# Rescheduled start-up of the three-layer interaction kernel: split weight loads, padded SBUF layouts, shorter Q lag, moved constant

A Trainium2 kernel in raw Bass, reviewed for correctness before it was run.

## The reference

~~~python
import numpy as np
import jax
import jax.numpy as jnp
def _softmax(x, axis=-1):
    return jax.nn.softmax(x, axis=axis)
def _gelu(x):
    return jax.nn.gelu(x, approximate=True)
def _silu(x):
    return jax.nn.silu(x)
def _sigmoid(x):
    return jax.nn.sigmoid(x)
def _layernorm(x, axis=-1, eps=1e-05):
    m = jnp.mean(x, axis=axis, keepdims=True)
    v = jnp.var(x, axis=axis, keepdims=True)
    return (x - m) / jnp.sqrt(v + eps)
def _scatter_add(tgt, idx, src, axis=0):
    return tgt.at[idx].add(src)
def _segment_sum(src, seg, n):
    return jax.ops.segment_sum(src, seg, n)
kernel_name = 'mk_rec_standalone_d1_rec_r8_704400'
def setup_inputs(seed: int=0):
    np.random.seed(seed)
    _w = jnp.asarray
    def _rec_inputs():
        import jax
        import jax.numpy as jnp
        _rk = jax.random.key(seed)
        r_inputs = -0.00103678 + 1.00048 * jax.random.normal(jax.random.fold_in(_rk, 1), (512, 40, 16), jnp.float32)
        return r_inputs
    r_inputs = _rec_inputs()
    def _L0_rec_setup():
        import jax, jax.numpy as jnp
        import numpy as np
        B, M, D = (256, 40, 16)
        UNITS = [100, 100, 100]
        W_SCALE = 0.05
        key = jax.random.key(seed)
        ks = jax.random.split(key, 6)
        inputs = jax.random.normal(ks[0], (B, M, D), dtype=jnp.float32)
        W0 = jax.random.normal(ks[1], (M, M, UNITS[0]), dtype=jnp.float32) * W_SCALE
        W1 = jax.random.normal(ks[2], (M, UNITS[0], UNITS[1]), dtype=jnp.float32) * W_SCALE
        W2 = jax.random.normal(ks[3], (M, UNITS[1], UNITS[2]), dtype=jnp.float32) * W_SCALE
        b0 = jnp.zeros((UNITS[0],), dtype=jnp.float32)
        b1 = jnp.zeros((UNITS[1],), dtype=jnp.float32)
        b2 = jnp.zeros((UNITS[2],), dtype=jnp.float32)
        lin_w = jax.random.normal(ks[4], (sum(UNITS), 1), dtype=jnp.float32) * W_SCALE
        lin_b = jnp.zeros((1,), dtype=jnp.float32)
        return {'inputs': inputs, 'W0': W0, 'W1': W1, 'W2': W2, 'b0': b0, 'b1': b1, 'b2': b2, 'lin_w': lin_w, 'lin_b': lin_b}
    _L0_rec_all = _L0_rec_setup()
    _L0_rec_in = {k: v for k, v in _L0_rec_all.items() if k in ('W0', 'W1', 'W2', 'b0', 'b1', 'b2', 'lin_w', 'lin_b')}
    del _L0_rec_all
    return {'r_inputs': r_inputs, 'L0_rec_W0': _L0_rec_in['W0'], 'L0_rec_W1': _L0_rec_in['W1'], 'L0_rec_W2': _L0_rec_in['W2'], 'L0_rec_b0': _L0_rec_in['b0'], 'L0_rec_b1': _L0_rec_in['b1'], 'L0_rec_b2': _L0_rec_in['b2'], 'L0_rec_lin_w': _L0_rec_in['lin_w'], 'L0_rec_lin_b': _L0_rec_in['lin_b']}
def reference(r_inputs, L0_rec_W0, L0_rec_W1, L0_rec_W2, L0_rec_b0, L0_rec_b1, L0_rec_b2, L0_rec_lin_w, L0_rec_lin_b):
    import jax
    import jax.numpy as jnp
    def _L0_rec_ref(inputs, W0, W1, W2, b0, b1, b2, lin_w, lin_b):
        import jax, jax.numpy as jnp
        import numpy as np
        B, M, D = (256, 40, 16)
        UNITS = [100, 100, 100]
        W_SCALE = 0.05
        Ws = [W0, W1, W2]
        bs = [b0, b1, b2]
        base = inputs
        curr = base
        logit = []
        for Wk, bk in zip(Ws, bs):
            z = jnp.einsum('bid,bjd->bdij', base, curr)
            curr = jnp.einsum('bdij,ijh->bhd', z, Wk) + bk[None, :, None]
            logit.append(curr)
        pooled = jnp.sum(jnp.concatenate(logit, axis=1), axis=-1)
        out = pooled @ lin_w + lin_b
        return out
    y = _L0_rec_ref(r_inputs, L0_rec_W0, L0_rec_W1, L0_rec_W2, L0_rec_b0, L0_rec_b1, L0_rec_b2, L0_rec_lin_w, L0_rec_lin_b)
    return y
_drawn_inputs = setup_inputs
def setup_inputs(seed=0):
    import zlib
    import numpy as np
    out = dict(_drawn_inputs(seed))
    spreads = {'L0_rec_b0': (0.0, 0.1), 'L0_rec_b1': (0.0, 0.292), 'L0_rec_b2': (0.0, 0.294)}
    factors = {}
    for name, (base, spread) in spreads.items():
        noise = np.random.default_rng([zlib.crc32(name.encode()), seed]).standard_normal(out[name].shape)
        drawn = base * np.exp(spread * noise) if base else spread * noise
        out[name] = jnp.asarray(drawn.astype(out[name].dtype))
    for name, factor in factors.items():
        out[name] = (out[name] * factor).astype(out[name].dtype)
    return out
~~~

## The kernel before

This version passed the check below.

~~~python
from contextlib import ExitStack
import concourse.bass as bass
from concourse import mybir
B, M, D = 512, 40, 16
H = 100
F = M + 1
J = H + 1
T = 3
C = (F // 2 + 1) // T
P = F + 1
K = T * P
U = D // 2
N = 2 * B
NCH = U * C
SLOTS = 2 * C
LAG = 11
BODY = 2 * C
PRODUCT_AT = 20
VP = 4
VK = M // VP
QT = 32
CONST_ROW = M // 4
GI = 5
LOWER = F // 2 + 1
UPPER = F - LOWER
NG = 5
GROUP_AT = [2 * GI * g for g in range(NG)] + [F]
W1_CUTS = (0, 1, 2, 3, NG)
DR = 64
LEFT = 2 * (C - 1)
RIGHT = P + T - 1 + C - 1 - F
DW = LEFT + F + RIGHT
DS = 6
WC_CUTS = (0, 1, 3, C)
WQ_CUTS = (0, 2, C)
GATHER = [(side, t, piece) for piece in range(len(WQ_CUTS) - 1) for t in range(T) for side in range(2)]
LOW_AT = 64
SW = 128 + C - 1
WARM = 6
E_AT = 0
Z_AT = E_AT + DR
ROW_AT = Z_AT + 2 * QT - 1
HOT_AT = ROW_AT + J
B2_AT = HOT_AT + QT
LB_AT = B2_AT + 1
SEL_AT = LB_AT + 1
SMALL = SEL_AT + SW
def build(nc, xa, xw, w0_pairs, w1x, w2h, small, out):
    fp32, f32r = mybir.dt.float32, mybir.dt.float32r
    ALU, ACT = mybir.AluOpType, mybir.ActivationFunctionType
    with ExitStack() as ctx:
        def sb(name, shape, dt=fp32):
            return ctx.enter_context(nc.sbuf_tensor(name, shape, dt))
        def sem(name):
            return ctx.enter_context(nc.semaphore(name))
        z_high = sb("z_high", [128, SLOTS, N], f32r)
        z_low = sb("z_low", [128, SLOTS, N], f32r)
        xb_z = sb("xb_z", [128, C, N])
        x_a = sb("x_a", [128, 2, N])
        wc_high = sb("wc_high", [128, C * J], f32r)
        wc_low = sb("wc_low", [128, C * J], f32r)
        wq_high = sb("wq_high", [128, C * J], f32r)
        wq_low = sb("wq_low", [128, C * J], f32r)
        pair_sb = sb("pair_sb", [128, 2, C * J])
        w2_d = sb("w2_d", [128, M * J])
        w1_post = sb("w1_post", [112, F * J])
        small_sb = sb("small_sb", [128, SMALL])
        select_r = sb("select_r", [K, SW], f32r)
        v_rows = sb("v_rows", [128, J])
        v_sb = sb("v_sb", [J, DR])
        const_sb = sb("const_sb", [1, 1])
        ones = sb("ones", [J, 1])
        warm_sb = sb("warm_sb", [128, B], mybir.dt.bfloat16)
        acc = sb("acc", [J, N])
        out_sb = sb("out_sb", [1, B])
        spread = small_sb[:, E_AT:E_AT + DR]
        lw3 = small_sb[0:H, Z_AT + QT - 1:Z_AT + QT]
        lw2_row = small_sb[0:H, ROW_AT:ROW_AT + J]
        lw2_hot = small_sb[0:H, HOT_AT:HOT_AT + QT]
        b2 = small_sb[0:H, B2_AT:B2_AT + 1]
        linb = small_sb[0:1, LB_AT:LB_AT + 1]
        select_sb = small_sb[0:K, SEL_AT:SEL_AT + SW]
        x_split = z_high[:, SLOTS - 1, :]
        c1_sb = [w1_post[0:J, i * N:(i + 1) * N] for i in range(2)]
        prod = w1_post[0:J, 2 * N:3 * N]
        c1_ps = [ctx.enter_context(nc.psum_tensor(f"c1_ps{i}", [128, N], fp32)) for i in range(2)]
        q_ps = [ctx.enter_context(nc.psum_tensor(f"q_ps{i}", [128, N], fp32)) for i in range(2)]
        sel_ps = (q_ps[0], c1_ps[1])
        warm_ps = q_ps[1][:, 0:B]
        v_ps = q_ps[1][:, 0:J]
        vt_ps = q_ps[1][0:J, B:B + DR]
        const_ps = q_ps[1][0:1, N - 1:N]
        d_ps = [q_ps[1][:, i * B:i * B + GI * J] for i in range(2)]
        out_ps = c1_ps[0][0:1, 0:B]
        d_dram = nc.dram_tensor("d_dram", [DR, DW * J], fp32, kind="Internal")
        xb_loaded = [sem(f"xb_loaded{c}") for c in range(C)]
        xa_loaded = [sem(f"xa_loaded{i}") for i in range(2)]
        w0_loaded = sem("w0_loaded")
        w1_loaded = [sem(f"w1_loaded{i}") for i in range(len(W1_CUTS) - 1)]
        w2_loaded = [sem(f"w2_loaded{i}") for i in range(VP)]
        small_loaded, selected = sem("small_loaded"), sem("selected")
        d_stored = sem("d_stored")
        dpair_loaded = [sem(f"dpair_loaded{i}") for i in range(len(WQ_CUTS) - 1)]
        out_stored = sem("out_stored")
        v_multiplied, v_rows_copied = sem("v_multiplied"), sem("v_rows_copied")
        v_turned, v_copied = sem("v_turned"), sem("v_copied")
        const_done = sem("const_done")
        const_copied, select_rounded = sem("const_copied"), sem("select_rounded")
        dgroup_done, dgroup_copied = sem("dgroup_done"), sem("dgroup_copied")
        wc_sums, wc_highs, wc_ready = sem("wc_sums"), sem("wc_highs"), sem("wc_ready")
        wq_sums, wq_highs, wq_ready = sem("wq_sums"), sem("wq_highs"), sem("wq_ready")
        filled, equals_cleared = sem("filled"), sem("equals_cleared")
        z_done, high_done, low_done = sem("z_done"), sem("high_done"), sem("low_done")
        c1_done, c1_psum_free, c1_copied = sem("c1_done"), sem("c1_psum_free"), sem("c1_copied")
        z_slots_free, q_psum_free = sem("z_slots_free"), sem("q_psum_free")
        xa_high, xa_split = sem("xa_high"), sem("xa_split")
        acc_done = sem("acc_done")
        last_q_done = sem("last_q_done")
        last_done, total_done, out_ready = sem("last_done"), sem("total_done"), sem("out_ready")
        block = ctx.enter_context(nc.Block())
        @block.sync
        def _(sp):
            def load_xa(u, par):
                sp.dma_start(x_a[:, par, :], xa[:, bass.ds(u * N, N)]).then_inc(xa_loaded[par], 16)
            def load_xb(u, c):
                sp.dma_start(xb_z[:, c, :], xw[c:c + 128, bass.ds(u * N, N)]).then_inc(xb_loaded[c], 16)
            def load_w0():
                sp.dma_start(pair_sb[:, :, :], w0_pairs).then_inc(w0_loaded, 16)
            def load_w2(i):
                cols = slice(i * VK * J, (i + 1) * VK * J)
                sp.dma_start(w2_d[0:112, cols], w2h[:, cols]).then_inc(w2_loaded[i], 16)
            def load_w1(i):
                cols = slice(GROUP_AT[W1_CUTS[i]] * J, GROUP_AT[W1_CUTS[i + 1]] * J)
                sp.dma_start(w1_post[:, cols], w1x[:, cols]).then_inc(w1_loaded[i], 16)
            def store_d(upper, column, first, n, rows=(0, DR)):
                r0, r1 = rows
                sp.dma_start(d_dram[r0:r1, column * J:(column + n) * J],
                             w2_d[DR * upper + r0:DR * upper + r1, first * J:(first + n) * J]).then_inc(d_stored, 16)
            def gather_d(side, t, piece):
                c0 = max(WQ_CUTS[piece], 1 if side == 1 and t == 0 else 0)
                c1 = WQ_CUTS[piece + 1]
                a, b = LEFT - (C - 1) * t, LEFT + t + c0
                row, column, c_step = (a, b, 1) if side == 0 else (b, a, DW)
                src = bass.AP(tensor=d_dram, offset=(row * DW + column) * J,
                              ap=[[(DW + 1) * J, P], [c_step * J, c1 - c0], [1, J]])
                sp.dma_start(pair_sb[P * t:P * (t + 1), side, c0 * J:c1 * J].rearrange("p (c j) -> p c j", j=J), src
                             ).then_inc(dpair_loaded[piece], 16)
            sp.dma_start(small_sb[:, :], small).then_inc(small_loaded, 16)
            load_xa(0, 0)
            load_xb(0, 0)
            load_w0()
            for i in range(VP):
                load_w2(i)
            for i in range(len(W1_CUTS) - 1):
                load_w1(i)
            load_xa(1, 1)
            for c in range(2):
                sp.wait_ge(low_done, c + 1)
                load_xb(1, c)
            sp.wait_ge(dgroup_copied, 2)
            store_d(0, LEFT + F, 0, RIGHT, (32, DR))
            sp.wait_ge(dgroup_copied, 4)
            store_d(1, LEFT + LOWER, 0, UPPER)
            store_d(1, 0, UPPER - LEFT, LEFT, (0, 32))
            store_d(0, LEFT, 0, 2 * GI)
            store_d(0, LEFT + 2 * GI, 2 * GI, 2 * GI)
            sp.wait_ge(dgroup_copied, NG)
            store_d(0, LEFT + 4 * GI, 4 * GI, LOWER - 4 * GI)
            sp.wait_ge(low_done, 3)
            load_xb(1, 2)
            sp.wait_ge(equals_cleared, 1)
            sp.wait_ge(d_stored, 16 * DS)
            for side, t, piece in GATHER:
                gather_d(side, t, piece)
            for c in range(3, C):
                sp.wait_ge(low_done, c + 1)
                load_xb(1, c)
            with sp.Fori(0, U // 2 - 1) as it:
                for par in range(2):
                    u = it * 2 + (2 + par)
                    sp.wait_ge(z_done, (it * 2 + (1 + par)) * C)
                    load_xa(u, par)
                    for c in range(C):
                        sp.wait_ge(low_done, (it * 2 + (1 + par)) * C + (c + 1))
                        load_xb(u, c)
            sp.wait_ge(out_ready, 1)
            sp.dma_start(out, out_sb[:, :]).then_inc(out_stored, 16)
            sp.wait_ge(out_stored, 16)
        @block.vector
        def _(dve):
            def form(it, m):
                u, c = divmod(m, C)
                dve.wait_ge(xa_loaded[u % 2], it * 16 + 16 * (u // 2 + 1))
                if 0 < m < C:
                    dve.wait_ge(selected, m)
                    x_b = sel_ps[m % 2][0:K, :]
                else:
                    dve.wait_ge(xb_loaded[c], it * 32 + 16 * (u if c > 0 else u + 1))
                    x_b = xb_z[0:K, c, :]
                nc.vector.tensor_tensor(xb_z[0:K, c, :], x_a[0:K, u % 2, :], x_b, ALU.mult).then_inc(z_done, 1)
            def split(it, m):
                c = m % C
                dve.wait_ge(high_done, it * BODY + (m + 1))
                dve.wait_ge(z_slots_free, it * BODY + (m + 1))
                nc.vector.tensor_tensor(z_low[0:K, m % SLOTS, :], xb_z[0:K, c, :],
                                        z_high[0:K, m % SLOTS, :].bitcast(fp32), ALU.subtract).then_inc(low_done, 1)
            def product(it, u):
                dve.wait_ge(z_slots_free, it * BODY + (SLOTS + C * (u + 1)))
                dve.wait_ge(c1_copied, it * 2 + (u + 1))
                dve.wait_ge(acc_done, it * 2 + (u + 1))
                nc.vector.tensor_tensor(prod, q_ps[u % 2][0:J, :], c1_sb[u % 2], ALU.mult).then_inc(q_psum_free, 1)
                dve.wait_ge(q_psum_free, it * 2 + (u + 3))
                nc.vector.tensor_tensor(acc[:, :], acc[:, :], prod, ALU.add).then_inc(acc_done, 1)
            def last_product(cols):
                nc.vector.tensor_tensor(prod[:, cols], q_ps[1][0:J, cols], c1_sb[1][:, cols],
                                        ALU.mult).then_inc(last_done, 1)
            def products(it, m0):
                for m in range(m0, m0 + BODY):
                    form(it, m)
                    if m >= PRODUCT_AT and (m - PRODUCT_AT) % C == 0:
                        product(it, (m - PRODUCT_AT) // C)
                    if m > 0:
                        split(it, m - 1)
            dve.wait_ge(xa_high, 1)
            nc.vector.tensor_tensor(x_split[LOW_AT:K], x_a[LOW_AT:K, 0, :], x_split[LOW_AT:K].bitcast(fp32),
                                    ALU.subtract).then_inc(xa_split, 1)
            products(0, 0)
            with dve.Fori(0, NCH // BODY - 1) as it:
                products(it, BODY)
            split(0, NCH - 1)
            product(0, U - 2)
            dve.wait_ge(acc_done, U)
            nc.vector.tensor_tensor(acc[:, 0:B], acc[:, 0:B], acc[:, B:N], ALU.add).then_inc(acc_done, 1)
            dve.wait_ge(c1_copied, U)
            dve.wait_ge(last_q_done, 1)
            last_product(slice(0, B))
            dve.wait_ge(last_done, 1)
            dve.wait_ge(acc_done, U + 1)
            nc.vector.tensor_tensor(acc[:, 0:B], acc[:, 0:B], prod[:, 0:B], ALU.add).then_inc(acc_done, 1)
            dve.wait_ge(last_q_done, 2)
            last_product(slice(B, B + B // 2))
            last_product(slice(B + B // 2, N))
        @block.scalar
        def _(act):
            def round_high(it, m):
                act.wait_ge(z_done, it * BODY + (m + 1))
                act.wait_ge(z_slots_free, it * BODY + (m + 1))
                nc.scalar.activation(z_high[0:K, m % SLOTS, :], xb_z[0:K, m % C, :], ACT.Copy).then_inc(high_done, 1)
            def copy_c1(it, u):
                act.wait_ge(c1_done, it * 2 + (u + 1))
                if u >= 1:
                    act.wait_ge(q_psum_free, it * 2 + (u + 1))
                nc.scalar.activation(c1_sb[u % 2], c1_ps[u % 2][0:J, :], ACT.Copy).then_inc(c1_copied, 1)
                act.wait_ge(c1_copied, it * 2 + (u + 1))
                act.sem_inc(c1_psum_free, 1)
            def copy_d(g):
                rows, n = (2 * DR, GI * J) if g < NG - 1 else (DR, J)
                act.wait_ge(dgroup_done, g + 1)
                nc.scalar.activation(w2_d[0:rows, g * GI * J:g * GI * J + n], d_ps[g % 2][0:rows, 0:n],
                                     ACT.Copy).then_inc(dgroup_copied, 1)
            act.wait_ge(small_loaded, 16)
            nc.scalar.activation(select_r[:, :], select_sb, ACT.Copy).then_inc(select_rounded, 1)
            act.wait_ge(const_done, 1)
            nc.scalar.activation(const_sb[:, :], const_ps, ACT.Identity, bias=linb,
                                 scale=float(D)).then_inc(const_copied, 1)
            act.wait_ge(xa_loaded[0], 16)
            nc.scalar.activation(x_split[0:K], x_a[0:K, 0, :], ACT.Copy).then_inc(xa_high, 1)
            for m in range(3):
                round_high(0, m)
            act.wait_ge(v_multiplied, 1)
            nc.scalar.activation(v_rows[:, :], v_ps, ACT.Copy).then_inc(v_rows_copied, 1)
            act.wait_ge(v_turned, 1)
            nc.scalar.activation(v_sb[:, :], vt_ps, ACT.Copy).then_inc(v_copied, 1)
            round_high(0, 3)
            copy_d(0)
            copy_d(1)
            round_high(0, 4)
            copy_d(2)
            copy_d(3)
            copy_d(4)
            act.wait_ge(dgroup_copied, NG)
            for m in range(5, BODY):
                if m == C:
                    act.wait_ge(z_done, C)
                    act.sem_inc(q_psum_free, 2)
                    act.sem_inc(c1_psum_free, 2)
                if m == PRODUCT_AT - 10:
                    copy_c1(0, 0)
                round_high(0, m)
            with act.Fori(0, NCH // BODY - 1) as it:
                for m in range(BODY, 2 * BODY):
                    if (m - PRODUCT_AT + 10) % C == 0:
                        copy_c1(it, (m - PRODUCT_AT + 10) // C)
                    round_high(it, m)
            copy_c1(0, U - 1)
            act.wait_ge(total_done, 1)
            nc.scalar.activation(out_sb[:, :], out_ps, ACT.Identity, bias=const_sb[0:1, 0:1]).then_inc(out_ready, 1)
        @block.gpsimd
        def _(pool):
            nc.gpsimd.memset(ones[:, :], 1.0)
            nc.gpsimd.memset(warm_sb[:, :], 0.0).then_inc(filled, 1)
            nc.gpsimd.memset(acc[:, :], 0.0).then_inc(acc_done, 1)
            nc.gpsimd.sem_inc(z_slots_free, SLOTS)
            def weights(i, cuts, high, low, sums, highs, ready):
                cols = slice(cuts[i] * J, cuts[i + 1] * J)
                nc.gpsimd.tensor_tensor(pair_sb[0:K, 0, cols], pair_sb[0:K, 0, cols], pair_sb[0:K, 1, cols],
                                        ALU.add).then_inc(sums, 1)
                pool.wait_ge(sums, i + 1)
                nc.gpsimd.tensor_copy(high[0:K, cols], pair_sb[0:K, 0, cols]).then_inc(highs, 1)
                pool.wait_ge(highs, i + 1)
                nc.gpsimd.tensor_tensor(low[0:K, cols], pair_sb[0:K, 0, cols], high[0:K, cols].bitcast(fp32),
                                        ALU.subtract).then_inc(ready, 1)
            pool.wait_ge(w0_loaded, 16)
            for i in range(len(WC_CUTS) - 1):
                weights(i, WC_CUTS, wc_high, wc_low, wc_sums, wc_highs, wc_ready)
            pool.wait_ge(wc_ready, len(WC_CUTS) - 1)
            nc.gpsimd.memset(pair_sb[0:P, 1, 0:J], 0.0).then_inc(equals_cleared, 1)
            pool.wait_ge(equals_cleared, 1)
            for i in range(len(WQ_CUTS) - 1):
                pool.wait_ge(dpair_loaded[i], 16 * sum(g[2] == i for g in GATHER))
                weights(i, WQ_CUTS, wq_high, wq_low, wq_sums, wq_highs, wq_ready)
        @block.tensor
        def _(pe):
            def chunk_products(ps, high, low, m):
                c, slot = m % C, m % SLOTS
                for k, (w, z) in enumerate(((high, z_high), (low, z_high), (high, z_low))):
                    for h in range(2):
                        last = nc.tensor.matmul(ps[0:J, h * B:(h + 1) * B], w[0:K, c * J:(c + 1) * J],
                                                z[0:K, slot, h * B:(h + 1) * B],
                                                start=(c == 0 and k == 0), stop=(c == C - 1 and k == 2))
                return last
            def last_q(m, cols):
                c, slot = m % C, m % SLOTS
                for k, (w, z) in enumerate(((wq_high, z_high), (wq_low, z_high), (wq_high, z_low))):
                    last = nc.tensor.matmul(q_ps[1][0:J, cols], w[0:K, c * J:(c + 1) * J], z[0:K, slot, cols],
                                            start=False, stop=(c == C - 1 and k == 2))
                return last
            def c1_chunk(it, m):
                u, c = divmod(m, C)
                if m in WC_CUTS[:-1]:
                    pe.wait_ge(wc_ready, WC_CUTS.index(m) + 1)
                pe.wait_ge(high_done, it * BODY + (m + 1))
                pe.wait_ge(low_done, it * BODY + (m + 1))
                if c == 0 and u >= 1:
                    pe.wait_ge(c1_psum_free, it * 2 + (u + 1))
                last = chunk_products(c1_ps[u % 2], wc_high, wc_low, m)
                if c == C - 1:
                    last.then_inc(c1_done, 1)
            def q_chunk(it, m):
                u, c = divmod(m, C)
                if m in WQ_CUTS[:-1]:
                    pe.wait_ge(wq_ready, WQ_CUTS.index(m) + 1)
                if c == 0:
                    pe.wait_ge(q_psum_free, it * 2 + (u + 1))
                chunk_products(q_ps[u % 2], wq_high, wq_low, m).then_inc(z_slots_free, 1)
            def select_xb(m):
                if m == 1:
                    pe.wait_ge(select_rounded, 1)
                    pe.wait_ge(xa_split, 1)
                if m > 2:
                    pe.wait_ge(z_done, m - 1)
                for h in range(2):
                    cols = slice(h * B, (h + 1) * B)
                    last = nc.tensor.matmul(sel_ps[m % 2][:, cols], select_r[:, m:m + 128], x_split[0:K, cols],
                                            start=True, stop=True)
                last.then_inc(selected, 1)
            def constant():
                nc.tensor.matmul(const_ps, lw3, b2, start=True, stop=True).then_inc(const_done, 1)
            def warm():
                nc.tensor.matmul(warm_ps, warm_sb[:, 0:128], warm_sb[:, :], start=True, stop=True)
            def v_piece(i):
                if i == 0:
                    pe.wait_ge(const_copied, 1)
                    nc.tensor.matmul(v_ps[0:QT, :], lw2_hot, lw2_row, start=True, stop=False)
                pe.wait_ge(w2_loaded[i], 16)
                for k in range(i * VK, (i + 1) * VK):
                    n, tile = divmod(k, 4)
                    last = nc.tensor.matmul(v_ps[QT * tile:QT * (tile + 1), :],
                                            small_sb[0:H, Z_AT + QT - 1 - n:Z_AT + 2 * QT - 1 - n],
                                            w2_d[0:H, k * J:(k + 1) * J], start=(n == 0 and tile > 0),
                                            stop=(n == M // 4 - 1))
                if i == VP - 1:
                    last.then_inc(v_multiplied, 1)
            def turn_v():
                pe.wait_ge(v_rows_copied, 1)
                nc.tensor.matmul(vt_ps, v_rows[:, :], spread, start=True, stop=True).then_inc(v_turned, 1)
            def d_group(g):
                if g == 0:
                    pe.wait_ge(v_copied, 1)
                if g in W1_CUTS:
                    pe.wait_ge(w1_loaded[W1_CUTS.index(g)], 16)
                if g >= 2:
                    pe.wait_ge(dgroup_copied, g - 1)
                n = (GI if g < NG - 1 else 1) * J
                first = GROUP_AT[g] * J
                last = nc.tensor.matmul(d_ps[g % 2][0:DR, 0:n], v_sb[:, :], w1_post[0:J, first:first + n],
                                        start=True, stop=True)
                if g < NG - 1:
                    last = nc.tensor.matmul(d_ps[g % 2][DR:2 * DR, 0:n], v_sb[:, :],
                                            w1_post[0:J, first + n:first + 2 * n], start=True, stop=True)
                last.then_inc(dgroup_done, 1)
            pe.wait_ge(small_loaded, 16)
            constant()
            pe.wait_ge(filled, 1)
            for _ in range(WARM):
                warm()
            select_xb(1)
            select_xb(2)
            select_xb(3)
            c1_chunk(0, 0)
            v_piece(0)
            v_piece(1)
            select_xb(4)
            c1_chunk(0, 1)
            v_piece(2)
            v_piece(3)
            select_xb(5)
            c1_chunk(0, 2)
            turn_v()
            d_group(0)
            d_group(1)
            select_xb(6)
            c1_chunk(0, 3)
            d_group(2)
            d_group(3)
            d_group(4)
            for m in range(4, LAG):
                c1_chunk(0, m)
            whole = (NCH - LAG) // BODY
            with pe.Fori(0, whole) as it:
                for m in range(LAG, LAG + BODY):
                    q_chunk(it, m - LAG)
                    c1_chunk(it, m)
            for m in range(LAG + whole * BODY, NCH):
                q_chunk(0, m - LAG)
                c1_chunk(0, m)
            for m in range(NCH - LAG, NCH - 2):
                q_chunk(0, m)
            for h in range(2):
                last_q(NCH - 2, slice(h * B, (h + 1) * B))
                last_q(NCH - 1, slice(h * B, (h + 1) * B)).then_inc(last_q_done, 1)
            pe.wait_ge(acc_done, U + 2)
            pe.wait_ge(c1_psum_free, U + 2)
            nc.tensor.matmul(out_ps, ones[:, :], acc[:, 0:B], start=True, stop=False)
            for i in range(2):
                pe.wait_ge(last_done, i + 2)
                last = nc.tensor.matmul(out_ps[:, i * B // 2:(i + 1) * B // 2], ones[:, :],
                                        prod[:, B + i * B // 2:B + (i + 1) * B // 2], start=False, stop=(i == 1))
            last.then_inc(total_done, 1)
def kernel(r_inputs, L0_rec_W0, L0_rec_W1, L0_rec_W2, L0_rec_b0, L0_rec_b1, L0_rec_b2, L0_rec_lin_w, L0_rec_lin_b):
    import numpy as np
    import concourse.bacc as bacc
    from concourse.bass_utils import run_bass_kernel_spmd
    x, w0, w1, w2, b0, b1, b2, lw, lb = (np.asarray(a) for a in (
        r_inputs, L0_rec_W0, L0_rec_W1, L0_rec_W2, L0_rec_b0, L0_rec_b1, L0_rec_b2, L0_rec_lin_w, L0_rec_lin_b))
    f = x.dtype
    xt = np.ones((F, D * B), f)
    xt[:M] = x.transpose(1, 2, 0).reshape(M, D * B)
    r = np.arange(K)
    t, p = r // P, r % P
    real = p < F
    a = (p - (C - 1) * t) % F
    xa = np.zeros((128, D * B), f)
    xa[:K][real] = xt[a[real]]
    xw = np.ascontiguousarray(xt[np.arange(SW) % F])
    full = np.zeros((F, F, J), f)
    full[:M, :M, :H] = w0
    full[M, M, :H] = b0
    full[M, M, H] = 1
    w0_pairs = np.zeros((128, 2, C, J), f)
    for c in range(C):
        b = (r + c) % F
        w0_pairs[:K, 0, c] = full[a, b]
        w0_pairs[:K, 1, c] = full[b, a]
    w0_pairs[:P, 1, 0] = 0
    w0_pairs[:K][~real] = 0
    w1f = np.zeros((112, F, J), f)
    w1f[:H, :M, :H] = w1.transpose(2, 0, 1)
    w1f[:H, M, H] = b1
    w1f[H, M, :H] = lw[:H, 0]
    order = []
    for g in range(NG):
        order += list(range(g * GI, min((g + 1) * GI, LOWER)))
        order += list(range(LOWER + g * GI, min(LOWER + (g + 1) * GI, F)))
    w1x = np.ascontiguousarray(w1f[:, order])
    w2h = np.zeros((112, M, J), f)
    w2h[:H, :, :H] = w2.transpose(2, 0, 1)
    small = np.zeros((128, SMALL), f)
    feature = (np.arange(DR) - LEFT) % F
    home = np.where(feature < M, QT * (feature % 4) + feature // 4, CONST_ROW)
    small[home, E_AT + np.arange(DR)] = 1
    small[:H, Z_AT + QT - 1] = lw[2 * H:, 0]
    small[0, ROW_AT:ROW_AT + H] = lw[H:2 * H, 0]
    small[0, ROW_AT + H] = 1
    small[0, HOT_AT + CONST_ROW] = 1
    small[:H, B2_AT] = b2
    small[0, LB_AT] = lb[0]
    for first in (0, 2 * P):
        small[first:first + F, SEL_AT:] = a[first:first + F, None] == np.arange(SW) % F
    arrays = {
        "xa": xa, "xw": xw, "w0_pairs": w0_pairs.reshape(128, 2, C * J), "w1x": w1x.reshape(112, F * J),
        "w2h": w2h.reshape(112, M * J), "small": small,
    }
    nc = bacc.Bacc("TRN2", target_bir_lowering=False, num_devices=1)
    args = {n: nc.dram_tensor(n, v.shape, mybir.dt.from_np(v.dtype), kind="ExternalInput").ap()
            for n, v in arrays.items()}
    out = nc.dram_tensor("out", (1, B), mybir.dt.float32, kind="ExternalOutput").ap()
    build(nc, out=out, **args)
    r = run_bass_kernel_spmd(nc, [arrays], core_ids=[0])
    return r.results[0]["out"].reshape(B, 1)
~~~

## The change

The change shortens the kernel's prologue. It splits the W0 load into chunk pieces and pads the W1 and W2 transfers to 128 partitions with 1024-column pieces. It merges D stores through `store_halves` and prepares the Q weights in four finer pieces. It also lowers `LAG` from 11 to 9, places the C1 copies with `C1_AT`, and adds warm-up matmuls. The small-parameter load and the constant term leave the front of the queue, so PE starts selecting and multiplying earlier.

~~~diff
--- before.py
+++ after.py
@@ -12,32 +12,36 @@
 U = D // 2
 N = 2 * B
 NCH = U * C
 SLOTS = 2 * C
-LAG = 11
+LAG = 9
 BODY = 2 * C
 PRODUCT_AT = 20
+C1_AT = 3 * C - LAG
 VP = 4
 VK = M // VP
+VW = 1024
 QT = 32
 CONST_ROW = M // 4
 GI = 5
 LOWER = F // 2 + 1
 UPPER = F - LOWER
 NG = 5
-GROUP_AT = [2 * GI * g for g in range(NG)] + [F]
+GW = 1024
+LAST = (F - 2 * GI * (NG - 1)) * J
 W1_CUTS = (0, 1, 2, 3, NG)
 DR = 64
 LEFT = 2 * (C - 1)
 RIGHT = P + T - 1 + C - 1 - F
 DW = LEFT + F + RIGHT
-DS = 6
+DS = 5
 WC_CUTS = (0, 1, 3, C)
 WQ_CUTS = (0, 2, C)
+PREP_CUTS = (0, 1, 2, 4, C)
 GATHER = [(side, t, piece) for piece in range(len(WQ_CUTS) - 1) for t in range(T) for side in range(2)]
 LOW_AT = 64
 SW = 128 + C - 1
-WARM = 6
+WARM = 20
 E_AT = 0
 Z_AT = E_AT + DR
 ROW_AT = Z_AT + 2 * QT - 1
 HOT_AT = ROW_AT + J
@@ -60,11 +64,11 @@
         wc_high = sb("wc_high", [128, C * J], f32r)
         wc_low = sb("wc_low", [128, C * J], f32r)
         wq_high = sb("wq_high", [128, C * J], f32r)
         wq_low = sb("wq_low", [128, C * J], f32r)
-        pair_sb = sb("pair_sb", [128, 2, C * J])
-        w2_d = sb("w2_d", [128, M * J])
-        w1_post = sb("w1_post", [112, F * J])
+        pair_sb = sb("pair_sb", [128, 2 * C * J])
+        w2_d = sb("w2_d", [128, VP * VW])
+        w1_post = sb("w1_post", [128, (NG - 1) * GW + LAST])
         small_sb = sb("small_sb", [128, SMALL])
         select_r = sb("select_r", [K, SW], f32r)
         v_rows = sb("v_rows", [128, J])
         v_sb = sb("v_sb", [J, DR])
@@ -79,8 +83,10 @@
         lw2_hot = small_sb[0:H, HOT_AT:HOT_AT + QT]
         b2 = small_sb[0:H, B2_AT:B2_AT + 1]
         linb = small_sb[0:1, LB_AT:LB_AT + 1]
         select_sb = small_sb[0:K, SEL_AT:SEL_AT + SW]
+        w0_sides = pair_sb.ap().rearrange("p (c s j) -> p c s j", s=2, j=J)
+        q_sides = pair_sb.ap().rearrange("p (s n) -> p s n", s=2)
         x_split = z_high[:, SLOTS - 1, :]
         c1_sb = [w1_post[0:J, i * N:(i + 1) * N] for i in range(2)]
         prod = w1_post[0:J, 2 * N:3 * N]
         c1_ps = [ctx.enter_context(nc.psum_tensor(f"c1_ps{i}", [128, N], fp32)) for i in range(2)]
@@ -94,9 +100,9 @@
         out_ps = c1_ps[0][0:1, 0:B]
         d_dram = nc.dram_tensor("d_dram", [DR, DW * J], fp32, kind="Internal")
         xb_loaded = [sem(f"xb_loaded{c}") for c in range(C)]
         xa_loaded = [sem(f"xa_loaded{i}") for i in range(2)]
-        w0_loaded = sem("w0_loaded")
+        w0_loaded = [sem(f"w0_loaded{i}") for i in range(len(WC_CUTS) - 1)]
         w1_loaded = [sem(f"w1_loaded{i}") for i in range(len(W1_CUTS) - 1)]
         w2_loaded = [sem(f"w2_loaded{i}") for i in range(VP)]
         small_loaded, selected = sem("small_loaded"), sem("selected")
         d_stored = sem("d_stored")
@@ -123,16 +129,21 @@
             def load_xa(u, par):
                 sp.dma_start(x_a[:, par, :], xa[:, bass.ds(u * N, N)]).then_inc(xa_loaded[par], 16)
             def load_xb(u, c):
                 sp.dma_start(xb_z[:, c, :], xw[c:c + 128, bass.ds(u * N, N)]).then_inc(xb_loaded[c], 16)
-            def load_w0():
-                sp.dma_start(pair_sb[:, :, :], w0_pairs).then_inc(w0_loaded, 16)
+            def load_w0(i):
+                cols = slice(WC_CUTS[i] * 2 * J, WC_CUTS[i + 1] * 2 * J)
+                sp.dma_start(pair_sb[:, cols], w0_pairs[:, cols]).then_inc(w0_loaded[i], 16)
             def load_w2(i):
-                cols = slice(i * VK * J, (i + 1) * VK * J)
-                sp.dma_start(w2_d[0:112, cols], w2h[:, cols]).then_inc(w2_loaded[i], 16)
+                cols = slice(i * VW, (i + 1) * VW)
+                sp.dma_start(w2_d[:, cols], w2h[:, cols]).then_inc(w2_loaded[i], 16)
             def load_w1(i):
-                cols = slice(GROUP_AT[W1_CUTS[i]] * J, GROUP_AT[W1_CUTS[i + 1]] * J)
+                cols = slice(W1_CUTS[i] * GW, min(W1_CUTS[i + 1] * GW, (NG - 1) * GW + LAST))
                 sp.dma_start(w1_post[:, cols], w1x[:, cols]).then_inc(w1_loaded[i], 16)
+            def store_halves(first, n):
+                dst = bass.AP(tensor=d_dram, offset=(LEFT + first) * J,
+                              ap=[[LOWER * J, 2], [DW * J, DR], [1, n * J]])
+                sp.dma_start(dst, w2_d[:, first * J:(first + n) * J]).then_inc(d_stored, 16)
             def store_d(upper, column, first, n, rows=(0, DR)):
                 r0, r1 = rows
                 sp.dma_start(d_dram[r0:r1, column * J:(column + n) * J],
                              w2_d[DR * upper + r0:DR * upper + r1, first * J:(first + n) * J]).then_inc(d_stored, 16)
@@ -142,38 +153,41 @@
                 a, b = LEFT - (C - 1) * t, LEFT + t + c0
                 row, column, c_step = (a, b, 1) if side == 0 else (b, a, DW)
                 src = bass.AP(tensor=d_dram, offset=(row * DW + column) * J,
                               ap=[[(DW + 1) * J, P], [c_step * J, c1 - c0], [1, J]])
-                sp.dma_start(pair_sb[P * t:P * (t + 1), side, c0 * J:c1 * J].rearrange("p (c j) -> p c j", j=J), src
+                sp.dma_start(q_sides[P * t:P * (t + 1), side, c0 * J:c1 * J].rearrange("p (c j) -> p c j", j=J), src
                              ).then_inc(dpair_loaded[piece], 16)
-            sp.dma_start(small_sb[:, :], small).then_inc(small_loaded, 16)
             load_xa(0, 0)
             load_xb(0, 0)
-            load_w0()
+            load_w0(0)
+            sp.dma_start(small_sb[:, :], small).then_inc(small_loaded, 16)
+            for i in range(1, len(WC_CUTS) - 1):
+                load_w0(i)
             for i in range(VP):
                 load_w2(i)
             for i in range(len(W1_CUTS) - 1):
                 load_w1(i)
             load_xa(1, 1)
-            for c in range(2):
+            sp.wait_ge(low_done, 1)
+            load_xb(1, 0)
+            sp.wait_ge(dgroup_copied, 2)
+            store_halves(0, 2 * GI)
+            store_d(0, LEFT + F, 0, RIGHT, (32, DR))
+            for c in range(1, 3):
                 sp.wait_ge(low_done, c + 1)
                 load_xb(1, c)
-            sp.wait_ge(dgroup_copied, 2)
-            store_d(0, LEFT + F, 0, RIGHT, (32, DR))
             sp.wait_ge(dgroup_copied, 4)
-            store_d(1, LEFT + LOWER, 0, UPPER)
+            store_halves(2 * GI, 2 * GI)
             store_d(1, 0, UPPER - LEFT, LEFT, (0, 32))
-            store_d(0, LEFT, 0, 2 * GI)
-            store_d(0, LEFT + 2 * GI, 2 * GI, 2 * GI)
             sp.wait_ge(dgroup_copied, NG)
             store_d(0, LEFT + 4 * GI, 4 * GI, LOWER - 4 * GI)
-            sp.wait_ge(low_done, 3)
-            load_xb(1, 2)
+            sp.wait_ge(low_done, 4)
+            load_xb(1, 3)
             sp.wait_ge(equals_cleared, 1)
             sp.wait_ge(d_stored, 16 * DS)
             for side, t, piece in GATHER:
                 gather_d(side, t, piece)
-            for c in range(3, C):
+            for c in range(4, C):
                 sp.wait_ge(low_done, c + 1)
                 load_xb(1, c)
             with sp.Fori(0, U // 2 - 1) as it:
                 for par in range(2):
@@ -213,18 +227,21 @@
                 nc.vector.tensor_tensor(acc[:, :], acc[:, :], prod, ALU.add).then_inc(acc_done, 1)
             def last_product(cols):
                 nc.vector.tensor_tensor(prod[:, cols], q_ps[1][0:J, cols], c1_sb[1][:, cols],
                                         ALU.mult).then_inc(last_done, 1)
+            def split_x():
+                dve.wait_ge(xa_high, 1)
+                nc.vector.tensor_tensor(x_split[LOW_AT:K], x_a[LOW_AT:K, 0, :], x_split[LOW_AT:K].bitcast(fp32),
+                                        ALU.subtract).then_inc(xa_split, 1)
             def products(it, m0):
                 for m in range(m0, m0 + BODY):
                     form(it, m)
+                    if m == 0:
+                        split_x()
                     if m >= PRODUCT_AT and (m - PRODUCT_AT) % C == 0:
                         product(it, (m - PRODUCT_AT) // C)
                     if m > 0:
                         split(it, m - 1)
-            dve.wait_ge(xa_high, 1)
-            nc.vector.tensor_tensor(x_split[LOW_AT:K], x_a[LOW_AT:K, 0, :], x_split[LOW_AT:K].bitcast(fp32),
-                                    ALU.subtract).then_inc(xa_split, 1)
             products(0, 0)
             with dve.Fori(0, NCH // BODY - 1) as it:
                 products(it, BODY)
             split(0, NCH - 1)
@@ -257,15 +274,12 @@
                 rows, n = (2 * DR, GI * J) if g < NG - 1 else (DR, J)
                 act.wait_ge(dgroup_done, g + 1)
                 nc.scalar.activation(w2_d[0:rows, g * GI * J:g * GI * J + n], d_ps[g % 2][0:rows, 0:n],
                                      ACT.Copy).then_inc(dgroup_copied, 1)
+            act.wait_ge(xa_loaded[0], 16)
+            nc.scalar.activation(x_split[0:K], x_a[0:K, 0, :], ACT.Copy).then_inc(xa_high, 1)
             act.wait_ge(small_loaded, 16)
             nc.scalar.activation(select_r[:, :], select_sb, ACT.Copy).then_inc(select_rounded, 1)
-            act.wait_ge(const_done, 1)
-            nc.scalar.activation(const_sb[:, :], const_ps, ACT.Identity, bias=linb,
-                                 scale=float(D)).then_inc(const_copied, 1)
-            act.wait_ge(xa_loaded[0], 16)
-            nc.scalar.activation(x_split[0:K], x_a[0:K, 0, :], ACT.Copy).then_inc(xa_high, 1)
             for m in range(3):
                 round_high(0, m)
             act.wait_ge(v_multiplied, 1)
             nc.scalar.activation(v_rows[:, :], v_ps, ACT.Copy).then_inc(v_rows_copied, 1)
@@ -277,21 +291,25 @@
             round_high(0, 4)
             copy_d(2)
             copy_d(3)
             copy_d(4)
+            act.wait_ge(const_done, 1)
+            nc.scalar.activation(const_sb[:, :], const_ps, ACT.Identity, bias=linb,
+                                 scale=float(D)).then_inc(const_copied, 1)
+            act.wait_ge(const_copied, 1)
             act.wait_ge(dgroup_copied, NG)
             for m in range(5, BODY):
                 if m == C:
                     act.wait_ge(z_done, C)
                     act.sem_inc(q_psum_free, 2)
                     act.sem_inc(c1_psum_free, 2)
-                if m == PRODUCT_AT - 10:
+                if m == C1_AT:
                     copy_c1(0, 0)
                 round_high(0, m)
             with act.Fori(0, NCH // BODY - 1) as it:
                 for m in range(BODY, 2 * BODY):
-                    if (m - PRODUCT_AT + 10) % C == 0:
-                        copy_c1(it, (m - PRODUCT_AT + 10) // C)
+                    if (m - C1_AT) % C == 0:
+                        copy_c1(it, (m - C1_AT) // C)
                     round_high(it, m)
             copy_c1(0, U - 1)
             act.wait_ge(total_done, 1)
             nc.scalar.activation(out_sb[:, :], out_ps, ACT.Identity, bias=const_sb[0:1, 0:1]).then_inc(out_ready, 1)
@@ -300,26 +318,31 @@
             nc.gpsimd.memset(ones[:, :], 1.0)
             nc.gpsimd.memset(warm_sb[:, :], 0.0).then_inc(filled, 1)
             nc.gpsimd.memset(acc[:, :], 0.0).then_inc(acc_done, 1)
             nc.gpsimd.sem_inc(z_slots_free, SLOTS)
-            def weights(i, cuts, high, low, sums, highs, ready):
-                cols = slice(cuts[i] * J, cuts[i + 1] * J)
-                nc.gpsimd.tensor_tensor(pair_sb[0:K, 0, cols], pair_sb[0:K, 0, cols], pair_sb[0:K, 1, cols],
-                                        ALU.add).then_inc(sums, 1)
-                pool.wait_ge(sums, i + 1)
-                nc.gpsimd.tensor_copy(high[0:K, cols], pair_sb[0:K, 0, cols]).then_inc(highs, 1)
-                pool.wait_ge(highs, i + 1)
-                nc.gpsimd.tensor_tensor(low[0:K, cols], pair_sb[0:K, 0, cols], high[0:K, cols].bitcast(fp32),
-                                        ALU.subtract).then_inc(ready, 1)
-            pool.wait_ge(w0_loaded, 16)
+            def weights(side0, side1, high, low, n, sums, highs, ready):
+                nc.gpsimd.tensor_tensor(side0, side0, side1, ALU.add).then_inc(sums, 1)
+                pool.wait_ge(sums, n)
+                nc.gpsimd.tensor_copy(high, side0).then_inc(highs, 1)
+                pool.wait_ge(highs, n)
+                nc.gpsimd.tensor_tensor(low, side0, high.bitcast(fp32), ALU.subtract).then_inc(ready, 1)
+            def chunks(tile, c0, c1):
+                return tile[0:K, c0 * J:c1 * J].rearrange("p (c j) -> p c j", j=J)
             for i in range(len(WC_CUTS) - 1):
-                weights(i, WC_CUTS, wc_high, wc_low, wc_sums, wc_highs, wc_ready)
+                c0, c1 = WC_CUTS[i], WC_CUTS[i + 1]
+                pool.wait_ge(w0_loaded[i], 16)
+                weights(w0_sides[0:K, c0:c1, 0, :], w0_sides[0:K, c0:c1, 1, :], chunks(wc_high, c0, c1),
+                        chunks(wc_low, c0, c1), i + 1, wc_sums, wc_highs, wc_ready)
             pool.wait_ge(wc_ready, len(WC_CUTS) - 1)
-            nc.gpsimd.memset(pair_sb[0:P, 1, 0:J], 0.0).then_inc(equals_cleared, 1)
+            nc.gpsimd.memset(q_sides[0:P, 1, 0:J], 0.0).then_inc(equals_cleared, 1)
             pool.wait_ge(equals_cleared, 1)
-            for i in range(len(WQ_CUTS) - 1):
-                pool.wait_ge(dpair_loaded[i], 16 * sum(g[2] == i for g in GATHER))
-                weights(i, WQ_CUTS, wq_high, wq_low, wq_sums, wq_highs, wq_ready)
+            for i in range(len(PREP_CUTS) - 1):
+                cols = slice(PREP_CUTS[i] * J, PREP_CUTS[i + 1] * J)
+                if PREP_CUTS[i] in WQ_CUTS:
+                    piece = WQ_CUTS.index(PREP_CUTS[i])
+                    pool.wait_ge(dpair_loaded[piece], 16 * sum(g[2] == piece for g in GATHER))
+                weights(q_sides[0:K, 0, cols], q_sides[0:K, 1, cols], wq_high[0:K, cols], wq_low[0:K, cols], i + 1,
+                        wq_sums, wq_highs, wq_ready)
         @block.tensor
         def _(pe):
             def chunk_products(ps, high, low, m):
                 c, slot = m % C, m % SLOTS
@@ -347,10 +370,10 @@
                 if c == C - 1:
                     last.then_inc(c1_done, 1)
             def q_chunk(it, m):
                 u, c = divmod(m, C)
-                if m in WQ_CUTS[:-1]:
-                    pe.wait_ge(wq_ready, WQ_CUTS.index(m) + 1)
+                if m in PREP_CUTS[:-1]:
+                    pe.wait_ge(wq_ready, PREP_CUTS.index(m) + 1)
                 if c == 0:
                     pe.wait_ge(q_psum_free, it * 2 + (u + 1))
                 chunk_products(q_ps[u % 2], wq_high, wq_low, m).then_inc(z_slots_free, 1)
             def select_xb(m):
@@ -369,17 +392,17 @@
             def warm():
                 nc.tensor.matmul(warm_ps, warm_sb[:, 0:128], warm_sb[:, :], start=True, stop=True)
             def v_piece(i):
                 if i == 0:
-                    pe.wait_ge(const_copied, 1)
                     nc.tensor.matmul(v_ps[0:QT, :], lw2_hot, lw2_row, start=True, stop=False)
                 pe.wait_ge(w2_loaded[i], 16)
+                first = i * (VW - VK * J)
                 for k in range(i * VK, (i + 1) * VK):
                     n, tile = divmod(k, 4)
                     last = nc.tensor.matmul(v_ps[QT * tile:QT * (tile + 1), :],
                                             small_sb[0:H, Z_AT + QT - 1 - n:Z_AT + 2 * QT - 1 - n],
-                                            w2_d[0:H, k * J:(k + 1) * J], start=(n == 0 and tile > 0),
-                                            stop=(n == M // 4 - 1))
+                                            w2_d[0:H, first + k * J:first + (k + 1) * J],
+                                            start=(n == 0 and tile > 0), stop=(n == M // 4 - 1))
                 if i == VP - 1:
                     last.then_inc(v_multiplied, 1)
             def turn_v():
                 pe.wait_ge(v_rows_copied, 1)
@@ -391,40 +414,39 @@
                     pe.wait_ge(w1_loaded[W1_CUTS.index(g)], 16)
                 if g >= 2:
                     pe.wait_ge(dgroup_copied, g - 1)
                 n = (GI if g < NG - 1 else 1) * J
-                first = GROUP_AT[g] * J
+                first = g * GW
                 last = nc.tensor.matmul(d_ps[g % 2][0:DR, 0:n], v_sb[:, :], w1_post[0:J, first:first + n],
                                         start=True, stop=True)
                 if g < NG - 1:
                     last = nc.tensor.matmul(d_ps[g % 2][DR:2 * DR, 0:n], v_sb[:, :],
                                             w1_post[0:J, first + n:first + 2 * n], start=True, stop=True)
                 last.then_inc(dgroup_done, 1)
-            pe.wait_ge(small_loaded, 16)
-            constant()
             pe.wait_ge(filled, 1)
             for _ in range(WARM):
                 warm()
             select_xb(1)
             select_xb(2)
+            c1_chunk(0, 0)
             select_xb(3)
-            c1_chunk(0, 0)
             v_piece(0)
+            c1_chunk(0, 1)
             v_piece(1)
             select_xb(4)
-            c1_chunk(0, 1)
             v_piece(2)
             v_piece(3)
-            select_xb(5)
             c1_chunk(0, 2)
             turn_v()
+            constant()
+            select_xb(5)
             d_group(0)
             d_group(1)
-            select_xb(6)
             c1_chunk(0, 3)
             d_group(2)
             d_group(3)
             d_group(4)
+            select_xb(6)
             for m in range(4, LAG):
                 c1_chunk(0, m)
             whole = (NCH - LAG) // BODY
             with pe.Fori(0, whole) as it:
@@ -466,26 +488,28 @@
     full = np.zeros((F, F, J), f)
     full[:M, :M, :H] = w0
     full[M, M, :H] = b0
     full[M, M, H] = 1
-    w0_pairs = np.zeros((128, 2, C, J), f)
+    w0_pairs = np.zeros((128, C, 2, J), f)
     for c in range(C):
         b = (r + c) % F
-        w0_pairs[:K, 0, c] = full[a, b]
-        w0_pairs[:K, 1, c] = full[b, a]
-    w0_pairs[:P, 1, 0] = 0
+        w0_pairs[:K, c, 0] = full[a, b]
+        w0_pairs[:K, c, 1] = full[b, a]
+    w0_pairs[:P, 0, 1] = 0
     w0_pairs[:K][~real] = 0
-    w1f = np.zeros((112, F, J), f)
+    w1f = np.zeros((128, F, J), f)
     w1f[:H, :M, :H] = w1.transpose(2, 0, 1)
     w1f[:H, M, H] = b1
     w1f[H, M, :H] = lw[:H, 0]
-    order = []
+    w1x = np.zeros((128, (NG - 1) * GW + LAST), f)
     for g in range(NG):
-        order += list(range(g * GI, min((g + 1) * GI, LOWER)))
-        order += list(range(LOWER + g * GI, min(LOWER + (g + 1) * GI, F)))
-    w1x = np.ascontiguousarray(w1f[:, order])
-    w2h = np.zeros((112, M, J), f)
-    w2h[:H, :, :H] = w2.transpose(2, 0, 1)
+        groups = [np.arange(g * GI, min((g + 1) * GI, LOWER)), np.arange(LOWER + g * GI, min(LOWER + (g + 1) * GI, F))]
+        part = w1f[:, np.concatenate(groups)].reshape(128, -1)
+        w1x[:, g * GW:g * GW + part.shape[1]] = part
+    w2h = np.zeros((128, VP, VW), f)
+    w2j = np.zeros((H, M, J), f)
+    w2j[:, :, :H] = w2.transpose(2, 0, 1)
+    w2h[:H, :, :VK * J] = w2j.reshape(H, VP, VK * J)
     small = np.zeros((128, SMALL), f)
     feature = (np.arange(DR) - LEFT) % F
     home = np.where(feature < M, QT * (feature % 4) + feature // 4, CONST_ROW)
     small[home, E_AT + np.arange(DR)] = 1
@@ -497,10 +521,10 @@
     small[0, LB_AT] = lb[0]
     for first in (0, 2 * P):
         small[first:first + F, SEL_AT:] = a[first:first + F, None] == np.arange(SW) % F
     arrays = {
-        "xa": xa, "xw": xw, "w0_pairs": w0_pairs.reshape(128, 2, C * J), "w1x": w1x.reshape(112, F * J),
-        "w2h": w2h.reshape(112, M * J), "small": small,
+        "xa": xa, "xw": xw, "w0_pairs": w0_pairs.reshape(128, 2 * C * J), "w1x": w1x,
+        "w2h": w2h.reshape(128, VP * VW), "small": small,
     }
     nc = bacc.Bacc("TRN2", target_bir_lowering=False, num_devices=1)
     args = {n: nc.dram_tensor(n, v.shape, mybir.dt.from_np(v.dtype), kind="ExternalInput").ap()
             for n, v in arrays.items()}
~~~

## The check

The check is the build for the chip, then a run in the instruction-level simulator with its race detector on. The run must end, and the outputs must be finite and agree with the reference within bounds. The ways it can end:

A. it passes
B. a data race: two accesses to the same memory (SBUF, PSUM or DRAM) that nothing orders, a PSUM bank conflict among them
C. a semaphore race: a wait that different increments can meet, or an increment or clear that is not ordered with a wait and can change what the wait sees
D. deadlock or hang: instructions wait on each other for ever, whether the build finds the cycle, the simulator stops, or the run times out
E. NaN or inf turns up in an output or on the way
F. wrong values: finite, but they differ from the reference by more than the check allows
G. a read of memory that was never written or still holds another tile's data, or an access out of bounds
H. the build refuses the kernel: no space, an operand or instruction that the hardware rules do not allow, or a check of the builder such as low-precision accumulation
I. the chip stops the program with an error

## The review, before the run

**Constants.** C=7, K=126, J=101, N=1024, NCH=56, SLOTS=BODY=14, LAG=9, C1_AT=12.

**PSUM, the main risk.** `q_ps[1]` spans two banks. `warm_ps`, `v_ps` and `d_ps[0]` sit in columns 0–511. `vt_ps` (512–575), `d_ps[1]` (512–1016) and `const_ps` (1023) share the second bank.

The old kernel ran `constant()` first, and `v_piece(0)` held PE at `pe.wait_ge(const_copied, 1)`. ACT's read of that bank was therefore over before `turn_v` wrote there.

The new PE order is `turn_v()`, `constant()`, `select_xb(5)`. `turn_v` increments `v_turned`, and ACT then reads with `nc.scalar.activation(v_sb[:, :], vt_ps, ACT.Copy)`. `constant()` has no wait, so PE writes `q_ps[1][0:1, 1023]` while ACT may be reading `vt_ps`. The columns are disjoint, but bank and quadrant 0 are the same.

PE first waits on `v_copied` in `d_group(0)`, which comes after `constant()`. ACT first waits on `const_done` after `copy_d(4)`. Neither edge orders this pair. The Trainium skill's PSUM page counts a TensorE write beside a ScalarE read of one bank and quadrant as a collision, whatever the columns. This place deserves the least trust.

The other new constant edges hold:
- The copy follows `copy_d(4)`, so the `d_ps[1]` writes of groups 1 and 3 are finished. Their `start=True` clears bits, not data.
- `act.wait_ge(const_copied, 1)` precedes the `q_psum_free` increment that admits chunk 7's `q_ps[1]` writes.

**Other PSUM reuse, safe.**
- `select_xb(m)` for m>2 waits `z_done` ≥ m−1, which covers the previous reader of its tensor.
- `q_chunk(0)` and `c1_chunk(7)` are gated by ACT's increments after `z_done` ≥ 7.

**Loop counts.**
- PE runs c1 0–8, then three trips (q 0–41, c1 9–50), then q 42–46 with c1 51–55, then q 47–53 and `last_q`.
- ACT copies c1 at m=12, then at 19 and 26 of each trip, then u=7: eight in all. `c1_psum_free` reaches 10.
- `copy_c1(u)` at ACT step 12+7u needs `c1_chunk(7u+6)` and `product(u-2)`, formed at DVE step 7u+6. Both precede it.
- `q_chunk(7u)` needs the same product, which asks for `q_chunk(7u-8)` and for `c1_copied` and `acc_done` counts that come earlier. No cycle.

**Start-up order.** `select_xb(6)` now follows `d_group(4)`. ACT reaches `copy_d(2)` with only `form(4)` and `select_xb(4)`, so it does not stall. SP's loads before the gathers need at most `low_done` 4.

**Dropped `small_loaded` wait on PE.** `select_xb(1)` waits on `select_rounded`, which ACT raises after its own `small_loaded` wait. Every PE read of `small_sb` comes later.

**pair_sb.** The two views overlap, but the memset waits for `wc_ready` 3 and the gathers wait for `equals_cleared`. Each piece has 6 gathers. `PREP_CUTS` 0, 1, 2, 4 give `wq_ready` 1–4, and PE waits at those same chunks.

**Layouts.**
- W2: `first + k*J` gives 1024·i at the start of each piece.
- W1: groups start at g·1024, 1010 columns fit, and the last ends at 4197.
- The host arrays match.

**D stores.** `store_halves` covers columns 12–31 and 33–52, and the others cover 32, 0–11 and 53–61. That makes five stores, matching `DS`. Its destination is `[2, 64, 1010]` against a `[128, 1010]` source. Element order agrees, and the SBUF side steps partitions only in dim 0. A strict shape check in the builder is a small risk.

**Space.** SBUF comes to about 211.6 kB per partition, against about 212,800 bytes usable.

**Numerics.** The high/low split and accumulation flags are unchanged. Every bank that is read has been written.

Chances: A 33%, B 51%, C 2%, D 2%, E 1%, F 2%, G 2%, H 6%, I 1%.

Forecast: B.

## The result

The version failed with a data race.

~~~text
PsumBankConflict: PSUM bank conflict (core 0): Activation READ(q_ps1) and the earlier PE WRITE(q_ps1) both use PSUM bank 7, partitions 0-31, and nothing orders them: the earlier instruction is PE instruction #89 and engine Activation is only synchronized with PE instructions through #88. Two engines may not access one 2048-byte PSUM bank within the same 32-partition quadrant at the same time, reads included and whether or not their bytes overlap (here partitions 0-0 on PE and 0-100 on Activation): the bank is one single-ported RAM per partition and the hardware does not arbitrate. On trn2 the NEFF runs to completion and NRT reports TRAINIUM_NC_ERROR_TYPE_PSUM_COLLISION (NRT_EXEC_COMPLETED_WITH_ERR, code 1004), a colliding read can return corrupted data and a colliding Activation or DVE write is mostly dropped; measured for every pairing of a PE write, an Activation read or write and a DVE read or write in one block, clean across quadrants and across banks. Order the two with a semaphore wait, or put them on different banks. (neuron-cc's scheduler fences such pairs, in a pass concourse does not run; Tile serializes the accesses to each PSUM bank.)
Prior Instruction I-835 :  PE Matmult out=[dt.float32@q_ps1_set+1023:[[1024, 1], [1, 1]]] in=[dt.float32@small_sb_set+260:[[396, 100], [1, 1]], dt.float32@small_sb_set+95:[[396, 100], [1, 1]]] start_tensor_calc=True stop_tensor_calc=True tile_size=(128, 32) tile_position=(0, 0)  update:S[const_done]++1
Current Instruction I-521 : ACT Activation wait:S[v_turned]>=1 out=[dt.float32@v_sb_set:[[64, 101], [1, 64]]] in=[dt.float32@q_ps1_set+512:[[1024, 101], [1, 64]], 0, 1, 0] func=ActivationFunctionType.Copy  update:S[v_copied]++1
~~~

## The repair

A later version passed the same check. Against the failing version:

~~~diff
--- before.py
+++ after.py
@@ -283,7 +283,10 @@
                 round_high(0, m)
             act.wait_ge(v_multiplied, 1)
             nc.scalar.activation(v_rows[:, :], v_ps, ACT.Copy).then_inc(v_rows_copied, 1)
+            act.wait_ge(const_done, 1)
             act.wait_ge(v_turned, 1)
+            nc.scalar.activation(const_sb[:, :], const_ps, ACT.Identity, bias=linb,
+                                 scale=float(D)).then_inc(const_copied, 1)
             nc.scalar.activation(v_sb[:, :], vt_ps, ACT.Copy).then_inc(v_copied, 1)
             round_high(0, 3)
             copy_d(0)
@@ -292,10 +295,6 @@
             copy_d(2)
             copy_d(3)
             copy_d(4)
-            act.wait_ge(const_done, 1)
-            nc.scalar.activation(const_sb[:, :], const_ps, ACT.Identity, bias=linb,
-                                 scale=float(D)).then_inc(const_copied, 1)
-            act.wait_ge(const_copied, 1)
             act.wait_ge(dgroup_copied, NG)
             for m in range(5, BODY):
                 if m == C:
@@ -410,6 +409,7 @@
             def d_group(g):
                 if g == 0:
                     pe.wait_ge(v_copied, 1)
+                    pe.wait_ge(const_copied, 1)
                 if g in W1_CUTS:
                     pe.wait_ge(w1_loaded[W1_CUTS.index(g)], 16)
                 if g >= 2:
@@ -436,8 +436,8 @@
             v_piece(2)
             v_piece(3)
             c1_chunk(0, 2)
+            constant()
             turn_v()
-            constant()
             select_xb(5)
             d_group(0)
             d_group(1)
~~~

## Which parts matter

Each of these was run through the same check:

- only the part of the repair at lines 286 to 287 (from `act.wait_ge(v_turned, 1)`) of the failing version: passed the check
- only the part of the repair at lines 295 to 298 (from `act.wait_ge(const_done, 1)`) of the failing version: failed with a data race, as before
- only the part of the repair at lines 413 to 413 (from `if g in W1_CUTS:`) of the failing version: failed with a data race, as before
- only the part of the repair at lines 439 to 440 (from `turn_v()`) of the failing version: passed the check

## Why

**The fault.** `q_ps[1]` is 1024 fp32 columns, so it fills two PSUM banks. Three tensors share its second bank: `vt_ps` at columns 512–575, `d_ps[1]` at 512–1016 and `const_ps` at column 1023. The tool calls this bank 7.

In the version before, PE ran `constant()` first and then stopped in `v_piece(0)` at `pe.wait_ge(const_copied, 1)`. ACT had finished with `const_ps` long before `turn_v()` wrote that bank. The change removes that wait and places the calls in this PE order:

- `turn_v()`, whose matmul writes `vt_ps` and increments `v_turned`
- `constant()`, which waits on nothing and writes `const_ps`
- `select_xb(5)`, then `d_group(0)`, which holds PE's first wait on `v_copied`

On ACT, `act.wait_ge(v_turned, 1)` is followed at once by the copy of `vt_ps` into `v_sb`. That wait covers PE only up to the `turn_v` matmul. The next PE instruction is the `constant` matmul.

The tool says the same. The earlier access is PE instruction #89, which writes `q_ps1_set+1023` and updates `const_done`. ACT is "only synchronized with PE instructions through #88". The current access reads `q_ps1_set+512` on partitions 0–100 after `v_turned`. PE writes partition 0, so both touch quadrant 0–31 of one bank.

No other wait orders the pair. `v_copied` is waited on only after `constant()`. ACT's wait on `const_done` stands after `copy_d(4)`, five D copies later than the `vt_ps` read.

**The repair.** Two parts each passed alone.

- Lines 439–440 put `constant()` before `turn_v()`. Matmuls complete in program order, so the existing wait on `v_turned` now covers the constant's write too.
- Lines 286–287 add `act.wait_ge(const_done, 1)` before the `vt_ps` read, plus an early copy of `const_ps`. The wait is what orders PE's write before ACT's read. PE does not depend on ACT between `turn_v()` and `constant()`, so the added wait makes no cycle.

Both create a real order between write and read, so each is a cure and does not merely silence the check. Together they are redundant with respect to this fault.

The other two parts failed alone with the same race. Removing lines 295–298 drops the late copy and its two waits, which the full repair no longer needs, and adds no order before the `vt_ps` read. With lines 286–287 alone, both copies ran. The second one rereads column 1023, which `d_ps[1]` does not reach, and the check passed.

The wait on `const_copied` in `d_group(0)` at line 413 concerns PE's later writes to the bank, not this pair. It holds `d_group(1)` back until the moved constant copy has read. The run of lines 286–287 passed without it, where `v_copied` comes from the ACT instruction after that copy. Alone, it could not be kept. `d_group(0)` would wait on PE for `const_copied`, while ACT's only constant copy stands after `copy_d(0)`, which waits for `d_group(0)`. The run of that part reported the race, so this cycle was not seen in a run.

**Not settled.** The report shows a missing order. It does not show that the accesses overlap in time, nor what value `v_sb` would have received. Lines 286–287 ran as one part, so the `const_done` wait without the early copy was not run.

## On a chip

Yes, if the two accesses overlap: the Trainium skill's page "PSUM — Partial Sum Buffer" says a TensorE write beside a ScalarE read of one bank and quadrant raises `PSUM_COLLISION` (status 1004) even at disjoint columns, and that the colliding read mostly returns wrong data. By the code, a corrupted `vt_ps` read would enter `v_sb`, and through it the D weights and the output. No chip run is shown.

## The review in hindsight

The review named the cause and chose the right letter. The deciding step was to lay out which tensors share the second bank of `q_ps[1]` and then follow the moved call: "`constant()` has no wait, so PE writes `q_ps[1][0:1, 1023]` while ACT may be reading `vt_ps`."

It then looked for an ordering edge from both sides, `v_copied` on PE and `const_done` on ACT, and found that each comes too late. The tool's message names exactly this pair. It also did not let disjoint columns excuse the pair, which is the tempting mistake here.

The main flaw is in the chances. After ruling out both edges it considered and citing the rule for disjoint columns, it left 33% on passing without naming any line that could order the two.

## What to carry to other kernels

When a change moves a small matmul or drops a wait in front of one, list every tensor that shares its PSUM bank and quadrant, and recheck each pair of accesses from different engines, whatever their columns. A semaphore raised by one matmul covers the PE instructions up to that one and not the next. An unrelated matmul placed just after the signal is therefore not ordered with the reader by that semaphore. The same matmul placed just before it is ordered before that reader, but its order against every other access to the bank must still be checked.
